# A change to a kernel

A Trainium2 kernel in raw Bass. Each change is traced through the code before it is run; then its result is given, and at the end why.

## The inputs

The reference program's inputs, by name, type and shape:

~~~text
x: float32 [8, 512, 256]
itok_B_0_7: int32 [8]
condB_tauraws: float32 [8]
cond_256: float32 [8, 64]
condB_bn2: float32 [8]
cond_1024: float32 [8, 256]
L0_cond_weight: float32 [8, 256, 256]
L0_cond_bias: float32 [8, 256]
L0_attn_Wq: float32 [256, 256]
L0_attn_Wk: float32 [256, 256]
L0_attn_Wv: float32 [256, 256]
L0_attn_Wo: float32 [256, 256]
L0_attn_G1: float32 [256, 16]
L0_attn_G2: float32 [16, 256]
L0_attn_gamma: float32 [256]
L0_attn_beta: float32 [256]
L0_attn_theta: float32 [16, 1, 16]
L0_cond2_tau_ctx: float32 []
L0_cond2_Wg: float32 [256, 512]
L0_cond2_bg: float32 [256]
L0_cond2_Wn1: float32 [64, 256]
L0_cond2_bn1: float32 [64]
L0_cond2_Wsoma: float32 [256, 256]
L0_cond2_bsoma: float32 [256]
L0_cond2_Wtemp: float32 [256, 256]
L0_cond2_btemp: float32 [256]
L0_cond2_Wout: float32 [256, 256]
L0_cond2_gamma: float32 [256]
L0_cond2_beta: float32 [256]
L0_ffn_w_gate: float32 [1024, 256]
L0_ffn_w_up: float32 [1024, 256]
L0_ffn_w_down: float32 [256, 1024]
~~~

## The kernel

This version passes the check below. Parts that the changes do not touch are left out, as marked.

~~~python
import concourse.bass as bass
from concourse import mybir
from contextlib import ExitStack
import numpy as np
NB, NT, CH = 8, 512, 256
NJ = 4
P = 128
NC, NU = NB * NJ, NB * 2
MAGIC = 12582912.0
WP = {}
_off = 0
for _n, _w in (("g1", 256), ("g2", 256), ("wo", 512), ("wg", 1024), ("wn1", 256), ("wsoma", 512), ("wtemp", 512),
# ... lines 13 to 25 left out
for _n, _w in (("ident", 128), ("mask", 128), ("diff", 32), ("low", 32), ("sub", 4), ("ncol", 4), ("tail", 1), ("pexp", 512)):
# ... lines 27 to 29 left out
PE_PERIOD = (
    ("mod", 1, -1), ("cond", 1, 1), ("ztr", 2, -5), ("gu", 2, -6), ("o", 2, 0), ("e", 2, 1), ("htr", 2, -7), ("ema", 2, -3),
    ("gtr", 2, -2), ("gtr", 2, -1), ("wo", 2, 0), ("gu", 2, -5), ("proj", 2, 2), ("dn", 2, -7), ("o", 2, 1), ("u", 1, -1),
    ("ttr", 1, -2), ("wo", 2, 1), ("temp", 1, -2), ("htr", 2, -6), ("proj", 2, 3), ("xtr", 2, 0), ("wout", 2, -4), ("wout", 2, -3),
    ("dn", 2, -6), ("qtr", 2, 2), ("xtr", 2, 1), ("ktr", 2, 2), ("ema", 2, -2), ("h1", 1, 0), ("soma", 1, 0), ("wsum", 1, 1),
    ("ktr", 2, 3), ("e", 2, 2), ("wg", 1, 0), ("qtr", 2, 3), ("ztr", 2, -4),
)
ACT_PERIOD = (
    ("blg", 1, -2), ("g", 2, -3), ("tk", 2, -5), ("fh", 2, -7), ("th", 2, 0), ("vg", 2, 0), ("ot", 2, -1), ("sin", 1, 0),
    ("tt", 1, -3), ("tp", 1, -3), ("th", 2, 1), ("hq", 2, -8), ("zc", 2, -6), ("tab", 1, 0), ("vg", 2, 1), ("zc", 2, -5),
    ("x1t", 2, -2), ("x1t", 2, -1), ("kT", 2, 0), ("qT", 2, 0), ("h1", 1, -1), ("tk", 2, -4), ("sm", 1, -1), ("kT", 2, 1),
    ("wgt", 1, -1), ("zq", 2, -6), ("qT", 2, 1), ("mt", 1, -1), ("tabs", 1, 0), ("yt", 1, 1), ("fh", 2, -6), ("zq", 2, -5),
    ("ot", 2, 0), ("hq", 2, -7), ("g", 2, -2),
)
DVE_PERIOD = (
    ("tab0", 1, 0), ("gt", 1, -2), ("ae", 1, -2), ("em", 2, -1), ("fr", 2, -8), ("og", 2, -2), ("fs", 2, -7), ("fin", 2, -9),
    ("sqk", 2, 0), ("on", 2, -2), ("fr", 2, -7), ("rq", 2, 0), ("og", 2, -1), ("tab1", 1, 0), ("ub", 1, -2), ("sg", 1, -3),
    ("rot", 1, 2), ("on", 2, -1), ("b4", 2, -4), ("sqk", 2, 1), ("rq", 2, 1), ("bn2", 1, -3), ("wred", 1, 0), ("fin", 2, -8),
    ("ctx", 1, -1), ("zn", 1, -3), ("quant", 1, 0), ("em", 2, 0), ("b4", 2, -3), ("tab2", 1, 0), ("fs", 2, -6), ("modv", 1, -1),
)
POOL_PERIOD = (
    ("xb", 2, -2), ("blend1", 1, -2), ("xb", 2, -1), ("rs", 2, -2), ("ml", 1, -2), ("hm", 2, -8), ("rk", 2, 0), ("x1", 2, -2),
# ... lines 52 to 58 stand in the diff
TAKES = {"gg": ("gg",), "wsum": ("wsum",), "cond": ("cond",), "proj": ("qk", "vg"), "qtr": ("qtr",), "ktr": ("ktr",),
         "e": ("e0", "e1", "e2", "e3"), "o": ("o",), "wo": ("wo",), "xtr": ("xtr",), "h1": ("h1",), "mod": ("mod",),
# ... lines 61 to 67 stand in the diff
        for job, a, b in period:
            n = a * k + b
            limit = LIMITS.get(job, a * NU)
            if 0 <= n < limit:
                yield job, n
class Once:
    def __init__(self, e):
        self.e, self.high = e, {}
    def wait_ge(self, sem, value):
        if value > self.high.get(sem, 0):
            self.high[sem] = value
            self.e.wait_ge(sem, value)
def build(nc, x, xT, condW, ids, wpack, wqkv, bpack, cpack, ffnw, out):
    f32, bf16, i32 = mybir.dt.float32, mybir.dt.bfloat16, mybir.dt.int32
    ALU = mybir.AluOpType
    ACT = mybir.ActivationFunctionType
    AX = mybir.AxisListType.X
    ctx = ExitStack()
    with ctx:
        def sb(name, shape, dt=f32):
            return ctx.enter_context(nc.sbuf_tensor(name, shape, dt))
        def sems(engine, names):
            return {n: ctx.enter_context(nc.semaphore(engine + "_" + n)) for n in names.split()}
# ... lines 91 to 94 left out
        IDS = sb("IDS", [1, NB], i32)
        WQ = sb("WQ", [P, 2, 1024])
        CS = sb("CS", [P, NJ, 512])
        L32 = sb("L32", [P, 2, 32])
        UBL = sb("UBL", [P, CH])
        END = sb("END", [P, 8])
        ENDS = sb("ENDS", [P, 4, 8])
        LA = sb("LA", [P, 16])
# ... lines 103 to 107 left out
        WS = sb("WS", [P, 8])
        X = sb("X", [P, NJ, CH])
# ... lines 110 to 126 left out
        X1 = sb("X1", [P, 3, NJ, CH])
# ... lines 128 to 132 left out
        MOD = sb("MOD", [P, 2, 2, 8])
        AE = sb("AE", [P, 2, 2, 32])
        MODT = sb("MODT", [P, 2, 16])
        ML = sb("ML", [P, 2, 8, 2, 32])
        G = sb("G", [P, 2, NJ, CH])
        UB = sb("UB", [P, 2, CH])
        B4 = sb("B4", [P, 2, 2, NJ, CH])
        TK = sb("TK", [P, 2, CH])
        TT = sb("TT", [P, 2, NT])
        SM = sb("SM", [P, 2, NT])
        TP = sb("TP", [P, 2, NT])
        BN2 = sb("BN2", [P, 4, 6])
        MV2 = sb("MV2", [P, 4, 2])
        RS2 = sb("RS2", [P, 4, 2])
        ZN = sb("ZN", [P, 4, CH])
        AM = sb("AM", [P, 8, 5])
        ZQ = sb("ZQ", [P, 4, CH], bf16)
        FT = sb("FT", [P, 2, 4])
        FH = sb("FH", [P, 1024])
        HP = sb("HP", [P, 2, 1024])
        X1S = X1[:, 1:3, :, :].rearrange("p a b c -> p (a b c)")
        STG = HP[:, :, :].rearrange("p a b -> p (a b)")
# ... lines 155 to 164 stand in the diff
                 "on ctx modv ae gt ub b4 sg bn2 mv2 z1 z2 z3 z4 z5 z6 zm f0 fs hp r1 r2 r3 r4 fq fin")
        g = sems("pool", "one ub0 v0 ex bl ml xb rk rs0 rs xg x1 rt0 rs2 hx hm")
        order = [(what, n) for job, n in jobs(PE_PERIOD, [("gg", 0)]) for what in TAKES.get(job, ())]
        place = {key: i for i, key in enumerate(order)}
        taken_out = {
            "gg": lambda n: (a["wgc"], 1), "wsum": lambda n: (v["ws1"], n + 1), "cond": lambda n: (a["yt"], n + 1), "qk": lambda n: (v["sqk"], n + 1),
            "vg": lambda n: (a["vg"], n + 1), "qtr": lambda n: (a["qT"], n + 1), "ktr": lambda n: (a["kT"], n + 1),
            "e0": lambda n: (v["em"], 4 * n + 1), "e1": lambda n: (v["em"], 4 * n + 2),
            "e2": lambda n: (v["em"], 4 * n + 3), "e3": lambda n: (v["em"], 4 * n + 4),
            "o": lambda n: (a["ot"], n + 1), "wo": lambda n: (v["og"], n + 1), "xtr": lambda n: (a["x1t"], n + 1),
            "h1": lambda n: (a["h1"], n + 1), "mod": lambda n: (a["mt"], n + 1), "wg": lambda n: (a["wgt"], n + 1),
            "soma": lambda n: (a["sm"], n + 1), "gtr": lambda n: (a["g"], n + 1), "u": lambda n: (v["ub"], n + 1),
            "ema": lambda n: (a["tk"], n + 1), "ttr": lambda n: (a["tt"], n + 1),
            "temp": lambda n: (a["tp"], n + 1), "wout": lambda n: (a["zc"], n + 1), "ztr": lambda n: (a["zq"], n + 1),
            "g0": lambda n: (v["fs"], 2 * n + 1), "p0": lambda n: (v["hp"], 2 * n + 1),
            "g1": lambda n: (v["fs"], 2 * n + 2), "p1": lambda n: (v["hp"], 2 * n + 2),
            "t0": lambda n: (a["hq"], 2 * n + 1), "t1": lambda n: (a["hq"], 2 * n + 2), "dn": lambda n: (v["fin"], n + 1),
        }
        def bank(what, n):
            return banks[place[what, n] % RING]
        def emptied(what, n):
            i = place[what, n] - RING
# ... lines 187 to 196 left out
        BL = B4[:, 1, :, :, :].rearrange("p i s c -> p (i s c)")
        bl = BL.rearrange("p (d c) -> p d c", d=8)
        blc = BL.rearrange("p (d c) -> p c d", d=8)
        BLG = W[:, 0:512].rearrange("p (i c) -> p i c", i=2)
        MX = FH[:, 256:512]
# ... lines 202 to 209 left out
            return bass.AP(q.tensor, q.offset, [list(q.ap[0]), [64, 8], [48, 2], [1, 16]])
        def vgroup(s, i):
            q = V[:, s, 128 * i:128 * i + 1]
            return bass.AP(q.tensor, q.offset, [list(q.ap[0]), [64, 2], [48, 2], [1, 16]])
        def states(c):
            return 3 * (c // 4) + min(c % 4 + 1, 3)
        block = ctx.enter_context(nc.Block())
        @block.sync
        def _(e0):
            e = Once(e0)
            def load(b):
                e.wait_ge(d["ids"], 16)
                e.wait_ge(a["yt"], 2 * b)
                r = e0.value_load(IDS[0:1, b:b + 1], min_val=0, max_val=NB - 1)
                e0.dma_start(CW[:, :], condW[bass.ds(r, 1), :, :].rearrange("a p n -> (a p) n")).then_inc(d["cw"], 16)
                e0.dma_start(XT[:, :, :], xT[b]).then_inc(d["xt"], 16)
            def xin(c):
                b, j = c // 4, c % 4
                e.wait_ge(g["x1"], c - 3)
# ... lines 229 to 256 stand in the diff
                if n == 2:
                    e.wait_ge(v["fw"], 2)
                e0.dma_start(FSTG[n][:, :], ffnw[n]).then_inc(d[f"ff{n}"], 16)
            e0.dma_start(IDS[:, :], ids).then_inc(d["ids"], 16)
            load(0)
            e0.dma_start(W[:, 0:512], wpack[:, 0:512]).then_inc(d["g12"], 16)
            e0.dma_start(WQ[:, :, 0:768], wqkv).then_inc(d["wq"], 16)
            e0.dma_start(W[:, 512:], wpack[:, 512:]).then_inc(d["wpk"], 16)
            e0.dma_start(B[:, BP["ga"][0]:], bpack[BP["ga"][0]:BPN].partition_broadcast(P)).then_inc(d["bgb"], 16)
            e0.dma_start(BL[:, :], bpack[BLEND].partition_broadcast(P)).then_inc(d["blb"], 16)
            for job, n in jobs(SP_PERIOD):
                if job == "load":
                    if n and n % 2 == 0:
                        load(n // 2)
                elif job == "xin":
                    xin(n)
                elif job == "st":
                    st(n)
                elif job == "ffw":
# ... lines 276 to 287 stand in the diff
            def mm(o, l, r, start=True, stop=True):
                return e0.matmul(o, l, r, start=start, stop=stop, skip_group_check=True)
            def tr(o, i):
                return e0.transpose(o, i, ident)
            def gg(n):
                e.wait_ge(d["g12"], 16)
                g1, g2 = w_("g1")[0:16, :], w_("g2")[0:16, :]
                bk = bank("gg", 0)
                for k in range(2):
                    m = mm(bk[:, k * 256:(k + 1) * 256], g1[:, k * P:(k + 1) * P], g2)
                m.then_inc(t["gg"], 1)
            def cond(u):
                b, tok = u // 2, slice(u % 2 * CH, u % 2 * CH + CH)
                e.wait_ge(d["cw"], 16 * (b + 1))
                e.wait_ge(d["xt"], 16 * (b + 1))
                e.wait_ge(*emptied("cond", u))
                bk = bank("cond", u)
                for o in range(2):
                    for h in range(2):
                        m = mm(bk[:, o * CH:(o + 1) * CH], CW[:, h * 256 + o * P:h * 256 + (o + 1) * P], XT[:, h, tok], h == 0, h == 1)
                m.then_inc(t["cond"], 1)
            def proj(c):
                cols = slice(c % 4 * P, (c % 4 + 1) * P)
                e.wait_ge(a["yt"], c // 2 + 1)
                e.wait_ge(d["wq"], 16)
# ... lines 313 to 319 left out
            def qtr(c):
                e.wait_ge(d["cpk"], 16)
                e.wait_ge(v["rq"], c + 1)
# ... lines 323 to 332 left out
            def energies(c):
# ... lines 334 to 343 left out
                if j < NJ - 1:
                    e.wait_ge(a["vg"], c + 1)
                    if c:
                        e.wait_ge(v["ss"], states(c - 1))
# ... lines 348 to 350 left out
            def outs(c):
                j, s = c % 4, c % 2
                e.wait_ge(v["em"], 4 * (c + 1))
                e.wait_ge(a["vg"], c + 1)
                if j:
                    e.wait_ge(v["ss"], states(c - 1))
# ... lines 357 to 377 left out
            def xtr(c):
                e.wait_ge(g["x1"], c + 1)
                e.wait_ge(*emptied("xtr", c))
                for i in range(2):
                    m = tr(bank("xtr", c)[:, i * P:(i + 1) * P], X1[:, c // 4 % 3, c % 4, i * P:(i + 1) * P])
                m.then_inc(t["xtr"], 1)
            def h1(u):
                k, tok = u // 2 % 2, slice(u % 2 * CH, u % 2 * CH + CH)
                e.wait_ge(a["x1t"], 2 * u + 2)
                e.wait_ge(*emptied("h1", u))
                wn1 = w_("wn1").rearrange("p (k n) -> p k n", k=2)
                for h in range(2):
                    m = mm(bank("h1", u)[:, 0:CH], wn1[:, h, :], X1T[:, k, h, tok], h == 0, h == 1)
                m.then_inc(t["h1"], 1)
# ... lines 392 to 400 left out
            def mod(u):
                e.wait_ge(a["h1"], u + 1)
                e.wait_ge(*emptied("mod", u))
                e.wait_ge(v["h1"], 1)
# ... lines 405 to 424 left out
            def ends(u):
# ... lines 426 to 429 left out
                for q in range(2):
                    j = 2 * i + q
                    m = mm(bank("u", u)[32 * j:32 * j + 32, 0:256], AE[:, i, q, :], G[:, b % 2, j, :])
                m.then_inc(t["u"], 1)
            def ema(c):
# ... lines 435 to 437 left out
                e.wait_ge(v["px"], 1)
                e.wait_ge(*emptied("ema", c))
                bk = bank("ema", c)
                for i in range(2):
                    for q in range(4):
                        mm(bk[32 * q:32 * q + 32, 0:256], ML[:, u % 2, 2 * q + s, i, :], B4[:, s, i, q, :], i == 0, False)
                e.wait_ge(v["ub"], u + 1)
                mm(bk[:, 0:256], PX[:, j * P:(j + 1) * P], UB[:, c // 4 % 2, :], False, True).then_inc(t["ema"], 1)
# ... lines 446 to 475 left out
            def gu(c):
                e.wait_ge(a["zq"], c + 1)
                e.wait_ge(v["fw"], 2)
# ... lines 479 to 493 left out
            def dn(c):
                e.wait_ge(a["hq"], 2 * c + 2)
                e.wait_ge(v["fw"], 3)
# ... lines 497 to 501 left out
            def wsum(n):
                e.wait_ge(v["wsm"], n + 1)
                e.wait_ge(g["one"], 1)
                e.wait_ge(*emptied("wsum", n))
                mm(bank("wsum", n)[:, 0:1], ONES[:, :].to_broadcast([P, P]), WS[:, n:n + 1]).then_inc(t["wsum"], 1)
            does = {"gg": gg, "cond": cond, "proj": proj, "qtr": qtr, "ktr": ktr, "e": energies, "o": outs, "wo": wo, "xtr": xtr,
                    "h1": h1, "soma": soma, "mod": mod, "wg": wg, "gtr": gtr, "u": ends, "ema": ema, "ttr": ttr, "temp": temp,
                    "wout": wout, "ztr": ztr, "gu": gu, "htr": htr, "dn": dn, "wsum": wsum}
            for job, n in jobs(PE_PERIOD, [("gg", 0)]):
                does[job](n)
        @block.scalar
        def _(e0):
# ... lines 514 to 516 left out
            def sin(n):
                for cs, red in ((0, RED), (1, RED2)):
                    e.wait_ge(v["red"], cs + 1)
                    dst = CS[:, :, :].rearrange("p j (h c d) -> p j h c d", h=16, c=2)[:, :, :, cs, :]
                    m = af(dst, red.rearrange("p (j h d) -> p j h d", j=NJ, h=16), ACT.Sin)
                m.then_inc(a["sin"], 1)
            def tab(n):
                e.wait_ge(v["p1"], 1)
                p1, p2 = FH[:, 0:16], FH[:, 16:32]
                af(p2, p1, ACT.Exp, scale=-1.0).then_inc(a["p2"], 1)
                e.wait_ge(a["p2"], 1)
                af(p1, p2, ACT.Ln, bias=1.0).then_inc(a["sp"], 1)
                e.wait_ge(g["ex"], 1)
                af(bl, bl, ACT.Exp).then_inc(a["ex"], 1)
            def tabs(n):
                e.wait_ge(v["la"], 1)
                e.wait_ge(d["cpk"], 16)
                af(ALC[:, :], LA[:, 8:9], ACT.Exp)
                for i in range(2):
                    af(L32[:, i, :], c_("diff"), ACT.Exp, scale=LA[:, 10 + i:11 + i])
                af(END[:, :], LA[:, 0:8], ACT.Exp, scale=c_("tail"))
                af(FH[:, 512:1024], PX, ACT.Exp, scale=LA[:, 9:10]).then_inc(a["tab"], 1)
            def blg(n):
                e.wait_ge(g["bl"], 1)
                for r in range(4):
                    af(BLG[32 * r:32 * r + 32, :, :], bl[32 * r:32 * r + 32, 2 * r:2 * r + 2, :], ACT.Copy).then_inc(a["blg"], 1)
# ... lines 543 to 549 left out
            def th(c):
                e.wait_ge(t["proj"], 2 * c + 1)
                e.wait_ge(v["rq"], c - 1)
                e.wait_ge(g["rk"], c - 1)
                af(TH[:, c % 2, :], bank("qk", c)[:, :], ACT.Tanh, scale=0.5).then_inc(a["th"], 1)
            def vg(c):
                e.wait_ge(t["proj"], 2 * c + 2)
                e.wait_ge(v["og"], c - 2)
# ... lines 558 to 579 left out
            def h1(u):
                e.wait_ge(t["h1"], u + 1)
                e.wait_ge(t["mod"], u - 1)
                af(H1[0:64, u % 2 * CH:u % 2 * CH + CH], bank("h1", u)[0:64, 0:CH], ACT.Gelu, bias=w_("bn1")[0:64, :]).then_inc(a["h1"], 1)
            def mt(u):
                m = slice(16 * (u % 2), 16 * (u % 2) + 16)
                e.wait_ge(t["mod"], u + 1)
                e.wait_ge(v["modv"], u - 1)
                af(MT[:, m], bank("mod", u)[:, m], ACT.Tanh, scale=0.5).then_inc(a["mt"], 1)
            def wgt(u):
                tok = slice(u % 2 * CH, u % 2 * CH + CH)
                e.wait_ge(t["wg"], u + 1)
                e.wait_ge(v["hb"], 1)
                e.wait_ge(t["gtr"], 2 * u - 2)
                for o in range(2):
                    m = af(WGT[:, o, tok], bank("wg", u)[:, o * CH:(o + 1) * CH], ACT.Tanh, bias=HB[:, o:o + 1], scale=0.5)
                m.then_inc(a["wgt"], 1)
            def sm(u):
                tok = slice(u % 2 * CH, u % 2 * CH + CH)
                e.wait_ge(t["soma"], u + 1)
                e.wait_ge(v["sg"], u - 1)
                for o in range(2):
                    m = af(SM[:, o, tok], bank("soma", u)[:, o * CH:(o + 1) * CH], ACT.Gelu, bias=w_("bsoma")[:, o:o + 1])
                m.then_inc(a["sm"], 1)
            def gg(c):
# ... lines 605 to 611 stand in the diff
                e.wait_ge(t["ttr"], c // 2)
                af(TK[:, c % 2, :], bank("ema", c)[:, 0:256], ACT.Copy).then_inc(a["tk"], 1)
            def tt(u):
                e.wait_ge(t["ttr"], u + 1)
                e.wait_ge(t["temp"], u - 1)
                af(TT[:, :, u % 2 * CH:u % 2 * CH + CH], bank("ttr", u)[:, :].rearrange("p (k n) -> p k n", k=2), ACT.Copy).then_inc(a["tt"], 1)
            def tp(u):
                tok = slice(u % 2 * CH, u % 2 * CH + CH)
                e.wait_ge(t["temp"], u + 1)
                e.wait_ge(v["hb"], 1)
                e.wait_ge(t["wout"], 2 * u - 2)
                for o in range(2):
                    m = af(TP[:, o, tok], bank("temp", u)[:, o * CH:(o + 1) * CH], ACT.Tanh, bias=HB[:, 4 + o:5 + o], scale=0.5)
                m.then_inc(a["tp"], 1)
            def zc(c):
                e.wait_ge(t["wout"], c + 1)
                e.wait_ge(t["ztr"], c - 3)
                af(ZN[:, c % 4, :], bank("wout", c)[:, 0:256], ACT.Copy).then_inc(a["zc"], 1)
            def zq(c):
                e.wait_ge(t["ztr"], c + 1)
                e.wait_ge(t["gu"], 2 * (c - 3))
                af(ZQ[:, c % 4, :], bank("ztr", c)[:, 0:256], ACT.Copy, bias=-MAGIC).then_inc(a["zq"], 1)
# ... lines 634 to 648 left out
            does = {"sin": sin, "tab": tab, "tabs": tabs, "yt": yt, "th": th, "vg": vg, "qT": qT, "kT": kT, "ot": ot, "x1t": x1t, "h1": h1, "mt": mt,
                    "wgt": wgt, "sm": sm, "g": gg, "tk": tk, "tt": tt, "blg": blg, "tp": tp, "zc": zc, "zq": zq, "fh": fh, "hq": hq}
            for job, n in jobs(ACT_PERIOD):
                does[job](n)
        @block.vector
        def _(e0):
# ... lines 655 to 657 left out
            def ts(o, x, s1, op0, s2=None, op1=None):
                return e0.tensor_scalar(o, x, s1, None, op0) if op1 is None else e0.tensor_scalar(o, x, s1, s2, op0, op1)
            def stt(o, x, s, y, op0, op1):
                return e0.scalar_tensor_tensor(o, x, s, y, op0, op1)
            def red(o, x, op, absolute=False):
                return e0.tensor_reduce(o, x, AX, op, apply_absolute_value=absolute)
            def rot(n):
                e.wait_ge(d["thb"], 16)
                e.wait_ge(d["cpk"], 16)
                for j in range(NJ):
                    m = ts(ANG[:, j * 256:(j + 1) * 256], b_("theta"), c_("ncol")[:, j:j + 1], ALU.mult)
                m.then_inc(v["rot"], 1)
                e.wait_ge(v["rot"], 1)
                for cs, r, off in ((0, RED, 0.25), (1, RED2, 0.0)):
                    k = 1 + 6 * cs
                    ts(RND, ANG, 1.0 / TWO_PI, ALU.mult, off, ALU.add).then_inc(v["rot"], 1)
                    e.wait_ge(v["rot"], k + 1)
                    ts(RND, RND, MAGIC, ALU.add, MAGIC, ALU.subtract).then_inc(v["rot"], 1)
                    e.wait_ge(v["rot"], k + 2)
                    stt(r, RND, -c1, ANG, ALU.mult, ALU.add).then_inc(v["rot"], 1)
                    e.wait_ge(v["rot"], k + 3)
                    stt(r, RND, -c2, r, ALU.mult, ALU.add).then_inc(v["rot"], 1)
                    e.wait_ge(v["rot"], k + 4)
                    stt(r, RND, -c3, r, ALU.mult, ALU.add).then_inc(v["rot"], 1)
                    e.wait_ge(v["rot"], k + 5)
                    ts(r, r, off * TWO_PI, ALU.add, 3.1415925, ALU.min).then_inc(v["rot"], 1)
                    e.wait_ge(v["rot"], k + 6)
                    ts(r, r, -3.1415925, ALU.max).then_inc(v["red"], 1)
            def tab0(n):
                e.wait_ge(d["wpk"], 16)
                ts(HB[:, :], W[:, WP["bg"][0]:WP["bg"][0] + 6], 0.5, ALU.mult).then_inc(v["hb"], 1)
                e0.memset(LA[:, :], 0.0).then_inc(v["la0"], 1)
                e.wait_ge(v["la0"], 1)
                e0.tensor_copy(LA[:, 0:9], b_("tau")).then_inc(v["la1"], 1)
                e0.tensor_copy(LA[:, 9:12], W[:, WP["taurow"][0]:WP["taurep"][1]]).then_inc(v["la1"], 1)
                e.wait_ge(v["la1"], 2)
                stt(FH[:, 0:16], LA[:, :], -1.0, LA[:, :], ALU.mult, ALU.max).then_inc(v["p1"], 1)
                e.wait_ge(d["blb"], 16)
                red(MX[:, :], blc, ALU.max).then_inc(v["mx"], 1)
            def tab1(n):
                e.wait_ge(a["sp"], 1)
                stt(LA[:, :], LA[:, :], 0.0, FH[:, 0:16], ALU.max, ALU.add).then_inc(v["la3"], 1)
                e.wait_ge(v["la3"], 1)
                ts(LA[:, :], LA[:, :], -1.0, ALU.mult).then_inc(v["la"], 1)
            def tab2(n):
                e.wait_ge(a["ex"], 1)
                red(MX[:, :], blc, ALU.add).then_inc(v["mx1"], 1)
                e.wait_ge(v["mx1"], 1)
                e0.reciprocal(MX[:, :], MX[:, :]).then_inc(v["mx2"], 1)
                e.wait_ge(a["tab"], 1)
                tt(L32[:, :, :], L32[:, :, :], c_("low").unsqueeze(1).to_broadcast([P, 2, 32]), ALU.mult)
                tt(ENDS[:, :, :], END[:, :].unsqueeze(1).to_broadcast([P, 4, 8]), c_("sub").unsqueeze(2).to_broadcast([P, 4, 8]), ALU.mult)
                stt(PX, PX, 1.0, FH[:, 512:1024], ALU.min, ALU.mult).then_inc(v["px"], 1)
            def wred(n):
                e.wait_ge(d[f"ff{n}"], 16)
                red(WS[:, n:n + 1], FSTG[n][:, :], ALU.add, True).then_inc(v["wsm"], 1)
            def quant(n):
                s = FSTG[n]
                e.wait_ge(t["wsum"], n + 1)
                ts(WS[:, n:n + 1], bank("wsum", n)[:, 0:1], 1.0 / 262144, ALU.mult, 1e-5, ALU.max).then_inc(v["ws1"], 1)
                e.wait_ge(v["ws1"], n + 1)
                e0.reciprocal(WS[:, 3 + n:4 + n], WS[:, n:n + 1]).then_inc(v["ws2"], 1)
                e.wait_ge(v["ws2"], n + 1)
                ts(s[:, :], s[:, :], WS[:, 3 + n:4 + n], ALU.mult, MAGIC, ALU.add).then_inc(v["wq1"], 1)
                e.wait_ge(v["wq1"], n + 1)
                ts(s[:, :], s[:, :], MAGIC + 1, ALU.min, MAGIC - 1, ALU.max).then_inc(v["wq2"], 1)
                e.wait_ge(v["wq2"], n + 1)
                ts(FW[:, n, :], s[:, :], MAGIC, ALU.subtract).then_inc(v["fw"], 1)
                if n == 1:
                    stt(WS[:, 6:7], WS[:, 0:1], 0.5, WS[:, 1:2], ALU.mult, ALU.mult)
                    ts(WS[:, 7:8], WS[:, 0:1], 0.5, ALU.mult).then_inc(v["wsx"], 1)
            def sqk(c):
                e.wait_ge(a["th"], c + 1)
                s = TH[:, c % 2, :]
                stt(s, s, 1.0, bank("qk", c)[:, :], ALU.add, ALU.mult).then_inc(v["sqk"], 1)
            def rq(c):
                e.wait_ge(v["sqk"], c + 1)
                e.wait_ge(a["sin"], 1)
                e.wait_ge(t["qtr"], c - 1)
                q = TH[:, c % 2, 0:256].rearrange("p (h d) -> p h d", h=16)
                tt(QP[:, c % 2, :].rearrange("p (h c d) -> p h c d", h=16, c=2), q.unsqueeze(2).to_broadcast([P, 16, 2, 16]),
                   CS[:, c % 4, :].rearrange("p (h c d) -> p h c d", h=16, c=2), ALU.mult).then_inc(v["rq"], 1)
            def em(c):
                e.wait_ge(t["e"], c + 1)
                e.wait_ge(t["o"], c)
                for i in range(4):
                    tt(EB[:, i, :, :], bank(f"e{i}", c)[:, :].rearrange("p (g n) -> p g n", g=4),
                       mask.unsqueeze(1).to_broadcast([P, 4, P]), ALU.mult).then_inc(v["em"], 1)
                if c % 4 < NJ - 1:
                    e.wait_ge(t["smm"], states(c))
                    tt(SS[:, c % 2, :].rearrange("p (i a n) -> p i a n", i=4, a=4), SB[:, 0:256].rearrange("p (i a n) -> p i a n", i=4, a=4),
                       c_("sub").unsqueeze(1).unsqueeze(3).to_broadcast([P, 4, 4, 16]), ALU.mult).then_inc(v["ss"], 1)
            def og(c):
                s = c % 2
                e.wait_ge(t["wo"], c + 1)
                e.wait_ge(g["x1"], c - 1)
                stt(OG[:, s, :], TG[:, c % 3, :], 1.0, bank("wo", c)[:, 0:256], ALU.add, ALU.mult).then_inc(v["og"], 1)
                e.wait_ge(v["og"], c + 1)
                e0.bn_stats(BN[:, s, :], OG[:, s, :]).then_inc(v["bn"], 1)
                e.wait_ge(v["bn"], c + 1)
                e0.bn_aggr(MV[:, s, :], BN[:, s, :]).then_inc(v["mv"], 1)
            def on(c):
                s = c % 2
                e.wait_ge(g["rs"], c + 1)
                ts(OG[:, s, :], OG[:, s, :], MV[:, s, 0:1], ALU.subtract, RS[:, s, 1:2], ALU.mult).then_inc(v["on"], 1)
            def scan(u):
                k, i, tok = u // 2 % 2, u % 2, slice(u % 2 * CH, u % 2 * CH + CH)
                e.wait_ge(a["x1t"], 2 * u + 2)
                e.wait_ge(t["wg"], u - 1)
                e.wait_ge(a["tab"], 1)
                for h in range(2):
                    if i:
                        e.wait_ge(v["ctx"], 2 * u)
                    e0.tensor_tensor_scan(CT[:, h, tok], ALC[:, 0:1].to_broadcast([P, CH]), X1T[:, k, h, tok],
                                          CT[:, h, CH - 1:CH] if i else 0.0, ALU.mult, ALU.add).then_inc(v["ctx"], 1)
# ... lines 773 to 779 stand in the diff
                e.wait_ge(v["modv"], u + 1)
                e.wait_ge(v["px"], 1)
                e.wait_ge(t["u"], u - 1)
                tt(AE[:, i, :, :].rearrange("p j (s d) -> p j s d", s=4), MOD[:, i, :, :].unsqueeze(2).to_broadcast([P, 2, 4, 8]),
                   ENDS[:, :, :].unsqueeze(1).to_broadcast([P, 2, 4, 8]), ALU.mult).then_inc(v["ae"], 1)
            def gt(u):
                k, tok = u // 2 % 2, slice(u % 2 * CH, u % 2 * CH + CH)
                e.wait_ge(a["wgt"], u + 1)
                stt(WGT[:, :, tok], WGT[:, :, tok], 1.0, X1T[:, k, :, tok], ALU.add, ALU.mult).then_inc(v["gt"], 1)
# ... lines 789 to 801 stand in the diff
            def sg(u):
                tok = slice(u % 2 * CH, u % 2 * CH + CH)
                e.wait_ge(a["tp"], u + 1)
                e.wait_ge(a["sm"], u + 1)
                stt(TP[:, :, tok], TP[:, :, tok], 1.0, SM[:, :, tok], ALU.add, ALU.mult).then_inc(v["sg"], 1)
            def bn2(u):
                for c in (2 * u, 2 * u + 1):
                    e.wait_ge(a["zc"], c + 1)
                    e0.bn_stats(BN2[:, c % 4, :], ZN[:, c % 4, :]).then_inc(v["bn2"], 1)
                for c in (2 * u, 2 * u + 1):
                    e.wait_ge(v["bn2"], c + 1)
                    e0.bn_aggr(MV2[:, c % 4, :], BN2[:, c % 4, :]).then_inc(v["mv2"], 1)
            def zn(u):
                pair = [(c, ZN[:, c % 4, :], AM[:, c % 8, :]) for c in (2 * u, 2 * u + 1)]
                for c, z, m in pair:
                    e.wait_ge(g["rs2"], c + 1)
                    ts(z, z, MV2[:, c % 4, 0:1], ALU.subtract, RS2[:, c % 4, 1:2], ALU.mult).then_inc(v["z1"], 1)
                for c, z, m in pair:
                    e.wait_ge(v["z1"], c + 1)
                    tt(z, z, b_("gc"), ALU.mult).then_inc(v["z2"], 1)
                for c, z, m in pair:
                    e.wait_ge(v["z2"], c + 1)
                    tt(z, z, b_("bc"), ALU.add).then_inc(v["z3"], 1)
                for c, z, m in pair:
                    e.wait_ge(v["z3"], c + 1)
                    red(m[:, 0:1], z, ALU.max, True).then_inc(v["z4"], 1)
                for c, z, m in pair:
                    e.wait_ge(v["z4"], c + 1)
                    ts(m[:, 1:2], m[:, 0:1], 1e-5, ALU.max, 1.0 / 127, ALU.mult).then_inc(v["z5"], 1)
                for c, z, m in pair:
                    e.wait_ge(v["z5"], c + 1)
                    e0.reciprocal(m[:, 2:3], m[:, 1:2]).then_inc(v["z6"], 1)
                e.wait_ge(v["wsx"], 1)
                for c, z, m in pair:
                    tt(m[:, 4:5], m[:, 1:2], WS[:, 7:8], ALU.mult).then_inc(v["f0"], 1)
                for c, z, m in pair:
                    e.wait_ge(v["z6"], c + 1)
                    ts(z, z, m[:, 2:3], ALU.mult, MAGIC, ALU.add).then_inc(v["zm"], 1)
                for c, z, m in pair:
                    stt(m[:, 3:4], m[:, 1:2], m[:, 1:2], WS[:, 6:7], ALU.mult, ALU.mult).then_inc(v["r1"], 1)
            def fs(c):
                s = c % 2
                e.wait_ge(v["fw"], 3)
                for n in range(2):
                    cols = slice(n * 512, (n + 1) * 512)
                    e.wait_ge(a["fh"], 2 * c + n + 1)
                    stt(FH[:, cols], FH[:, cols], 1.0, bank(f"g{n}", c)[:, :], ALU.add, ALU.mult).then_inc(v["fs"], 1)
# ... lines 849 to 851 left out
            def fr(c):
# ... lines 853 to 856 left out
                red(f[:, 0:1], HP[:, s, :], ALU.max, True).then_inc(v["r2"], 1)
                e.wait_ge(v["r2"], c + 1)
                e.wait_ge(v["r1"], c + 1)
                ts(f[:, 1:2], f[:, 0:1], m[:, 3:4], ALU.mult, 1e-5, ALU.max).then_inc(v["r3"], 1)
                e.wait_ge(v["r3"], c + 1)
                e0.reciprocal(f[:, 2:3], f[:, 1:2]).then_inc(v["r4"], 1)
                ts(f[:, 3:4], f[:, 1:2], WS[:, 2:3], ALU.mult, 1.0 / 127, ALU.mult)
                e.wait_ge(v["r4"], c + 1)
                ts(f[:, 2:3], f[:, 2:3], m[:, 3:4], ALU.mult, 127.0, ALU.mult).then_inc(v["fq"], 1)
            def fin(c):
                e.wait_ge(t["dn"], c + 1)
                e.wait_ge(v["fq"], c + 1)
                r = X1[:, c // 4 % 3, c % 4, :]
                stt(r, bank("dn", c)[:, 0:256], FT[:, c % 2, 3:4], r, ALU.mult, ALU.add).then_inc(v["fin"], 1)
            e0.memset(H1[64:65, :], 1.0).then_inc(v["h1"], 1)
            e0.memset(EPS[:, 0:1], 64e-5)
            e0.memset(EPS[:, 1:2], 4e-5)
            e0.memset(EPS[:, 2:3], -0.5).then_inc(v["eps"], 1)
            e.wait_ge(d["cpk"], 16)
            e0.tensor_copy(IDB[:, :], ident).then_inc(v["idb"], 1)
            does = {"rot": rot, "tab0": tab0, "tab1": tab1, "tab2": tab2, "wred": wred, "quant": quant, "sqk": sqk, "rq": rq, "em": em, "og": og,
                    "on": on, "ctx": scan, "modv": modv, "ae": ae, "gt": gt, "ub": ub, "b4": b4, "sg": sg, "bn2": bn2, "zn": zn, "fs": fs, "fr": fr, "fin": fin}
            for job, n in jobs(DVE_PERIOD):
                does[job](n)
        @block.gpsimd
        def _(e0):
# ... lines 883 to 885 left out
            def rk(c):
                e.wait_ge(v["sqk"], c + 1)
                e.wait_ge(a["sin"], 1)
                e.wait_ge(t["o"], c - 1)
                k = TH[:, c % 2, 256:512].rearrange("p (h d) -> p h d", h=16)
                tt(KP[:, c % 2, :].rearrange("p (h c d) -> p h c d", h=16, c=2), k.unsqueeze(2).to_broadcast([P, 16, 2, 16]),
                   CS[:, c % 4, :].rearrange("p (h c d) -> p h c d", h=16, c=2), ALU.mult).then_inc(g["rk"], 1)
            def xb(c):
                j = c % 4
                e.wait_ge(d[f"x{j}"], 16 * (c // 4 + 1))
                e.wait_ge(d["bgb"], 16)
                tt(X[:, j, :], X[:, j, :], b_("ba"), ALU.add).then_inc(g["xb"], 1)
            def rs(c):
                s = c % 2
                e.wait_ge(v["mv"], c + 1)
                e.wait_ge(v["eps"], 1)
                e.wait_ge(v["on"], c - 1)
                e0.tensor_scalar(RS[:, s, 0:1], MV[:, s, 1:2], EPS[:, 0:1], None, ALU.add).then_inc(g["rs0"], 1)
                e.wait_ge(g["rs0"], c + 1)
                tt(RS[:, s, 1:2], RS[:, s, 0:1], EPS[:, 2:3], ALU.pow).then_inc(g["rs"], 1)
            def x1(c):
                b, j, s = c // 4, c % 4, c % 2
                e.wait_ge(v["on"], c + 1)
# ... lines 909 to 915 stand in the diff
            def rs2(c):
                s = c % 4
                e.wait_ge(v["mv2"], c + 1)
                e.wait_ge(v["z1"], c - 3)
                e0.tensor_scalar(RS2[:, s, 0:1], MV2[:, s, 1:2], EPS[:, 1:2], None, ALU.add).then_inc(g["rt0"], 1)
                e.wait_ge(g["rt0"], c + 1)
                tt(RS2[:, s, 1:2], RS2[:, s, 0:1], EPS[:, 2:3], ALU.pow).then_inc(g["rs2"], 1)
            def hm(c):
                s = c % 2
                e.wait_ge(v["fq"], c + 1)
                e0.tensor_scalar(HP[:, s, :], HP[:, s, :], FT[:, s, 2:3], MAGIC, ALU.mult, ALU.add).then_inc(g["hx"], 1)
                e.wait_ge(g["hx"], c + 1)
                e.wait_ge(t["htr"], 2 * c)
# ... lines 929 to 935 stand in the diff
                   MODT[:, s, :].rearrange("p (q i) -> p q i", q=8).unsqueeze(3).to_broadcast([P, 8, 2, 32]), ALU.mult).then_inc(g["ml"], 1)
            def blend0(n):
                e.wait_ge(v["mx"], 1)
                tt(bl, bl, MX[:, :].unsqueeze(1).to_broadcast([P, 8, CH]), ALU.subtract).then_inc(g["ex"], 1)
            def blend1(n):
                e.wait_ge(v["mx2"], 1)
                tt(bl, bl, MX[:, :].unsqueeze(1).to_broadcast([P, 8, CH]), ALU.mult).then_inc(g["bl"], 1)
            e0.memset(ONES[:, :], 1.0).then_inc(g["one"], 1)
            e0.memset(UB[:, :, :], 0.0).then_inc(g["ub0"], 1)
            e0.memset(V[:, :, :], 0.0).then_inc(g["v0"], 1)
            does = {"rk": rk, "xb": xb, "rs": rs, "x1": x1, "rs2": rs2, "hm": hm, "blend0": blend0, "blend1": blend1, "ml": ml}
            for job, n in jobs(POOL_PERIOD):
                does[job](n)
def _cols(a, k):
    a = np.asarray(a)
    return np.ascontiguousarray(a.reshape(k, P, -1).transpose(1, 0, 2).reshape(P, -1))
def _pad(a):
    a = np.asarray(a)
    o = np.zeros((P, a.shape[1]), a.dtype)
    o[:a.shape[0]] = a
    return o
def _wide(a):
    o = np.zeros((a.shape[0], P), a.dtype)
    o[:, :a.shape[1]] = a
    return o
def _constants():
    p, f = np.arange(P)[:, None], np.arange(P)[None, :]
    tok = np.arange(512)[None, :]
    parts = {
        "ident": np.eye(P), "mask": (f >= p) * 1.0, "diff": np.maximum(f[:, :32] - p % 32, 0), "low": (f[:, :32] >= p % 32) * 1.0,
        "sub": (p // 32 == f[:, :4]) * 1.0,
# ... lines 967 to 969 left out
def kernel(**inputs):
# ... lines 971 to 1003 left out
    args = [nc.dram_tensor(n, v.shape, _mybir.dt.from_np(v.dtype), kind="ExternalInput").ap() for n, v in arrays.items()]
    o = nc.dram_tensor("out", (8, 4, P, 256), _mybir.dt.float32, kind="ExternalOutput").ap()
# ... lines 1006 to 1008 left out
~~~

## The check

Each version is built for the chip and then run in the instruction-level simulator with its race detector on. The run must end, and the outputs must be finite and agree with the reference within bounds. A version can fail by a data race, a semaphore race, a deadlock, NaN or inf, wrong values, a read of memory that it has not written, or a refusal by the build. The simulator fills memory that was never written with NaN and refuses most reads of bytes that still belong to an earlier tile. The race detector takes semaphore waits and drains, with what follows from them, as order. Queue order serves between TensorE's matmuls and transposes, except in the row-tile case below; on another engine it does not order a compute instruction's write after an earlier compute instruction's read, whatever the distance. It also counts as data races, when nothing orders them, two engines on one PSUM bank and 32-partition quadrant, reads included; two matmuls from different row tiles of one tiling mode into one bank and quadrant; and two Pool instructions in which different Q7 cores both read or both write the same 16 partitions, the cores being counted from each operand's start partition. A wait on an engine's compute instruction covers its earlier compute instructions. Most reads of SBUF or PSUM bytes last written under another tensor's name are refused, padding included.

## Change 1, to the kernel above

~~~diff
--- before.py
+++ after.py
@@ -52,7 +52,7 @@
     ("rs", 2, -1), ("x1", 2, -1), ("hm", 2, -7), ("rk", 2, 1), ("rs2", 2, -6), ("blend0", 1, 2), ("rs2", 2, -5),
 )
 SP_PERIOD = (
-    ("ubl", 1, 0), ("st", 2, -11), ("xin", 2, 5), ("modt", 1, 0), ("load", 1, 3), ("st", 2, -10), ("ffw", 1, 3), ("g4", 1, 0),
+    ("uw", 1, 0), ("ubl", 1, 0), ("st", 2, -11), ("xin", 2, 5), ("mw", 1, 0), ("mr", 1, 0), ("load", 1, 3), ("st", 2, -10), ("ffw", 1, 3), ("gw", 2, 0), ("gw", 2, 1), ("gr", 2, 0), ("gr", 2, 1),
     ("xin", 2, 6),
 )
 PERIODS = range(-3, NU + 6)
@@ -61,7 +61,7 @@
          "wg": ("wg",), "soma": ("soma",), "gtr": ("gtr",), "u": ("u",), "ema": ("ema",), "ttr": ("ttr",), "temp": ("temp",), "wout": ("wout",),
          "ztr": ("ztr",), "gu": ("g0", "p0", "g1", "p1"), "htr": ("t0", "t1"), "dn": ("dn",)}
 RING = 7
-LIMITS = {"sin": 1, "blg": 1, "rot": 1, "tab": 1, "tabs": 1, "tab0": 1, "tab1": 1, "tab2": 1, "blend0": 1, "blend1": 1, "ubl": 1, "wred": 3, "wsum": 3, "quant": 3, "ffw": 3}
+LIMITS = {"sin": 1, "blg": 1, "rot": 1, "tab": 1, "tabs": 1, "tab0": 1, "tab1": 1, "tab2": 1, "blend0": 1, "blend1": 1, "uw": 1, "ubl": 1, "wred": 3, "wsum": 3, "quant": 3, "ffw": 3}
 def jobs(period, first=()):
     yield from first
     for k in PERIODS:
@@ -155,10 +155,13 @@
         HM = sb("HM", [P, 1024], bf16)
         IDB = sb("IDB", [P, P], bf16)
         HQ = sb("HQ", [P, 2, 1024], bf16)
+        GS = nc.dram_tensor("g_rows", (2, 32, NJ, CH), f32, kind="Internal").ap()
+        MS = nc.dram_tensor("mod_rows", (2, 2, NJ, 32, 4, 2), f32, kind="Internal").ap()
+        US = nc.dram_tensor("blend_rows", (8, CH), f32, kind="Internal").ap()
         banks = [ctx.enter_context(nc.psum_tensor(f"ps{i}", [P, 512], f32)) for i in range(8)]
         SB = banks[7]
         d = sems("dma", "ids cpk thb g12 wq wpk bgb blb ubl xt cw" + "".join(f" ff{i}" for i in range(3))
-                 + "".join(f" x{j}" for j in range(NJ)) + "".join(f" st{i}" for i in range(12)) + " mt0 mt1 g4")
+                 + "".join(f" x{j}" for j in range(NJ)) + "".join(f" st{i}" for i in range(3)) + " uw mw0 mw1 mr0 mr1 gw0 gw1 gr0 gr1")
         t = sems("pe", "gg wsum cond proj qtr ktr e smm o wo xtr h1 mod wg soma gtr u ema ttr temp wout ztr gu htr dn")
         a = sems("act", "wgc sin p2 sp tab ex yt th vg qT kT ot x1t h1 mt wgt sm g tk tt tp zc blg zq fh hq")
         v = sems("dve", "h1 idb eps rot red hb la0 la1 p1 la3 la px mx mx1 mx2 wsm ws1 ws2 wq1 wq2 fw wsx sqk rq em ss og bn mv "
@@ -229,28 +232,37 @@
                 e0.dma_start(X[:, j, :], x[b, :, j, :]).then_inc(d[f"x{j}"], 16)
             def st(c):
                 e.wait_ge(v["fin"], c + 1)
-                e0.dma_start(out[c // 4, c % 4], X1[:, c // 4 % 3, c % 4, :]).then_inc(d[f"st{c % 12}"], 16)
+                e0.dma_start(out[c // 4, c % 4], X1[:, c // 4 % 3, c % 4, :]).then_inc(d[f"st{c // 4 % 3}"], 16)
+            def uw(n):
+                e.wait_ge(g["bl"], 1)
+                e0.dma_start(US, BL[0:1, :].rearrange("p (d c) -> p d c", d=8)).then_inc(d["uw"], 16)
             def ubl(n):
-                e.wait_ge(g["bl"], 1)
-                for j in range(16):
-                    e0.dma_start(UBL[8 * j:8 * j + 8, :], BL[0:1, :].rearrange("p (d c) -> p d c", d=8)).then_inc(d["ubl"], 16)
-            def g4(u):
-                j = 2 * (u % 2)
-                e.wait_ge(a["g"], 2 * u + 2)
-                e.wait_ge(t["ema"], 2 * u)
+                e.wait_ge(d["uw"], 16)
+                e0.dma_start(UBL[:, :], US.unsqueeze(0).to_broadcast([16, 8, CH])).then_inc(d["ubl"], 16)
+            def gw(c):
+                s = c % 2
+                e.wait_ge(a["g"], c + 1)
+                e.wait_ge(d[f"gr{s}"], 16 * (c // 2))
+                e0.dma_start(GS[s].rearrange("i q c -> q i c"), G[:, c // 4 % 2, c % 4, :]).then_inc(d[f"gw{s}"], 16)
+            def gr(c):
+                s = c % 2
+                e.wait_ge(t["ema"], c - 1)
                 e.wait_ge(a["blg"], 4)
-                e.wait_ge(d["ubl"], 256)
-                for sub in range(4):
-                    for r in range(4):
-                        e0.dma_start(B4[32 * r:32 * r + 32, :, 0, sub, :], G[32 * sub:32 * sub + 32, u // 2 % 2, j:j + 2, :]).then_inc(d["g4"], 16)
-            def modt(u):
+                e.wait_ge(d["ubl"], 16)
+                e.wait_ge(d[f"gw{s}"], 16 * (c // 2 + 1))
+                e0.dma_start(B4[:, s, 0, :, :].rearrange("p q c -> p (q c)"), GS[s].rearrange("i q c -> i (q c)").unsqueeze(0).to_broadcast([4, 32, NJ * CH])).then_inc(d[f"gr{s}"], 16)
+            def mw(u):
                 s = u % 2
                 e.wait_ge(v["modv"], u + 1)
+                e.wait_ge(d[f"mr{s}"], 64 * (u // 2))
+                e0.dma_start(MS[s].rearrange("j q i r n -> (q i) j (r n)"), MOD[:, s, :, :]).then_inc(d[f"mw{s}"], 16)
+            def mr(u):
+                s = u % 2
                 e.wait_ge(g["ml"], u - 1)
-                for sub in range(4):
-                    for r in range(4):
-                        e0.dma_start(MODT[32 * r:32 * r + 32, s, 4 * sub:4 * sub + 4].rearrange("p (j i) -> p j i", j=2),
-                                     MOD[32 * sub:32 * sub + 32, s, :, 2 * r:2 * r + 2]).then_inc(d[f"mt{s}"], 16)
+                e.wait_ge(d[f"mw{s}"], 16 * (u // 2 + 1))
+                for r in range(4):
+                    e0.dma_start(MODT[32 * r:32 * r + 32, s, :].rearrange("p (m n) -> p m n", n=2),
+                                 MS[s, :, :, :, r, :].rearrange("j q i n -> i (j q) n")).then_inc(d[f"mr{s}"], 16)
             def ffw(n):
                 if n == 1:
                     e.wait_ge(v["red"], 2)
@@ -276,12 +288,18 @@
                     ffw(n)
                 elif job == "ubl":
                     ubl(n)
-                elif job == "modt":
-                    modt(n)
-                elif job == "g4":
-                    g4(n)
-            for i in range(12):
-                e.wait_ge(d[f"st{i}"], 16 * len(range(i, NC, 12)))
+                elif job == "uw":
+                    uw(n)
+                elif job == "gw":
+                    gw(n)
+                elif job == "gr":
+                    gr(n)
+                elif job == "mw":
+                    mw(n)
+                elif job == "mr":
+                    mr(n)
+            for i in range(3):
+                e.wait_ge(d[f"st{i}"], 64 * len(range(i, NB, 3)))
         @block.tensor
         def _(e0):
             e = Once(e0)
@@ -605,7 +623,7 @@
                 u = c // 2
                 e.wait_ge(t["gtr"], c + 1)
                 e.wait_ge(t["u"], u - 3)
-                e.wait_ge(d["g4"], 256 * (u - 3))
+                e.wait_ge(d[f"gw{c % 2}"], 16 * (c // 2 - 3))
                 af(G[:, c // 4 % 2, c % 4, :], bank("gtr", c)[:, 0:256], ACT.Copy).then_inc(a["g"], 1)
             def tk(c):
                 e.wait_ge(t["ema"], c + 1)
@@ -773,7 +791,7 @@
             def modv(u):
                 i = u % 2
                 e.wait_ge(a["mt"], u + 1)
-                e.wait_ge(d[f"mt{i}"], 256 * (u // 2))
+                e.wait_ge(d[f"mw{i}"], 16 * (u // 2))
                 ts(MOD[:, i, :, :], MT[:, 16 * i:16 * i + 16].rearrange("p (j d) -> p j d", j=2), 0.25, ALU.mult, 0.5, ALU.add).then_inc(v["modv"], 1)
             def ae(u):
                 i = u % 2
@@ -789,13 +807,13 @@
             def ub(u):
                 rows = slice(64 * (u % 2), 64 * (u % 2) + 64)
                 e.wait_ge(t["u"], u + 1)
-                e.wait_ge(d["ubl"], 256)
+                e.wait_ge(d["ubl"], 16)
                 e.wait_ge(g["ub0"], 1)
                 e.wait_ge(t["ema"], 2 * u)
                 tt(UB[rows, u // 2 % 2, :], bank("u", u)[rows, 0:256], UBL[rows, :], ALU.mult).then_inc(v["ub"], 1)
             def b4(c):
                 s = c % 2
-                e.wait_ge(d["g4"], 256 * (c // 2 + 1))
+                e.wait_ge(d[f"gr{s}"], 16 * (c // 2 + 1))
                 for i in (1, 0):
                     m = tt(B4[:, s, i, :, :], B4[:, s, 0, :, :], BLG[:, i, :].unsqueeze(1).to_broadcast([P, NJ, CH]), ALU.mult)
                 m.then_inc(v["b4"], 1)
@@ -909,7 +927,7 @@
                 tt(OG[:, s, :], OG[:, s, :], b_("ga"), ALU.mult).then_inc(g["xg"], 1)
                 e.wait_ge(g["xg"], c + 1)
                 e.wait_ge(g["xb"], c + 1)
-                e.wait_ge(d[f"st{c % 12}"], 16 * (c // 12))
+                e.wait_ge(d[f"st{b % 3}"], 64 * (b // 3))
                 if 4 <= c < 12:
                     e.wait_ge(v["fw"], 1)
                 tt(X1[:, b % 3, j, :], OG[:, s, :], X[:, j, :], ALU.add).then_inc(g["x1"], 1)
@@ -929,7 +947,7 @@
                 e0.tensor_scalar(HM[:, :], HP[:, s, :], -MAGIC, 1.0, ALU.add, ALU.mult).then_inc(g["hm"], 1)
             def ml(u):
                 s = u % 2
-                e.wait_ge(d[f"mt{s}"], 256 * (u // 2 + 1))
+                e.wait_ge(d[f"mr{s}"], 64 * (u // 2 + 1))
                 e.wait_ge(v["px"], 1)
                 e.wait_ge(t["ema"], 2 * u - 2)
                 tt(ML[:, s, :, :, :], L32[:, :, :].unsqueeze(1).to_broadcast([P, 8, 2, 32]),
~~~

### Trace

1. The diff, hunk by hunk.
- SP_PERIOD: `modt`, `g4` replaced by `uw`, `mw`, `mr`, two `gw`, two `gr`. LIMITS gains `uw: 1`.
- Allocation: DRAM `GS` (2,32,4,256), `MS` (2,2,4,32,4,2), `US` (8,256). Semaphores: `st` 12 to 3; `mt0 mt1 g4` replaced by nine names.
- SP bodies: `st`, `uw`, `ubl`, `gw`, `gr`, `mw`, `mr`, touching UBL, G, B4, MOD, MODT. The dispatch and the final waits follow.
- ACT `g`: waits on `gw{c%2}`. DVE `modv`, `ub`, `b4`: waits on `mw`, `ubl`, `gr`.
- Pool `x1`: `st{b % 3}` at `64 * (b // 3)`. Pool `ml`: `mr{s}` at 64 per pair.

2. Semaphore budget. Removed: 12+3 = 15. Added: 3+9 = 12. The total falls, so the 256 limit in the Trainium skill's overview is no nearer. No SBUF is added.

3. Can `st` counts mix? Batch b adds 4×16 = 64 to `st{b%3}`. For c=12 (b=3), `x1` waits for 64 on st0, reachable only with all four stores of batch 0. Stores of batch 3 wait for `fin`, which follows `x1` of that batch, so they cannot fill the count early. At the end: i=0 has b=0,3,6 and waits 192; i=1 has 1,4,7 and waits 192; i=2 has 2,5 and waits 128. All are exact. This closes on `e.wait_ge(v["fin"], c + 1)`.

4. `uw` and `ubl`. `uw(0)` waits `g["bl"]` 1, then writes all of US from BL partition 0: 8×256 elements. `ubl` waits `uw` 16 and reads US, so the DRAM bytes are written before they are read; the DMA page requires exactly this full completion wait. The destination is 128×256 = 32768 elements and the source 16×8×256 = 32768. UBL row 8a+d takes US row d, as the old loop of 16 copies gave. The zero-step dimension is on the source, which that page permits. `ub` waits for 16, the full count of one DMA.

5. Does `gr(1)` overwrite BL while something still reads it? BL is `B4[:, 1, ...]`. `gr` waits `a["blg"]` 4 and `d["ubl"]` 16. The latter DMA was issued after SP saw `uw` 16, so both readers are finished. `b4(1)` writes the second half of BL only after `gr1` reaches 16. Closed.

6. The data of the `gw`/`gr` pair. `GS[s].rearrange("i q c -> q i c")` receives G partition 32q+i at GS[s,i,q,:]. `gr` reads [4,32,1024] into `B4[:, s, 0]`, so B4[32r+i, s, 0, q, :] = G[32q+i, batch, c%4, :]. The old copy wrote B4[32r+i, s, 0, sub, :] from G[32sub+i, batch, j+s, :]. Equal. SBUF keeps dimension 0 as its partition dimension; the split dimensions lie on the DRAM side.

7. `gw`/`gr` counts. c=0: `gw` waits gr0 ≥ 0, `gr` waits gw0 ≥ 16. c=2: `gw` waits gr0 ≥ 16, then `gr` waits gw0 ≥ 32 and ema ≥ 1, which is ema(0), the former reader of B4 slot 0. c=31: `gw` waits gr1 ≥ 240 and `gr` waits gw1 ≥ 256 and ema ≥ 30. At most one DMA per semaphore is in flight. `b4(c)` waits `gr{s}` 16*(c//2+1), and through SP inherits the ema wait for its write of `B4[:, s, 1]`. Closed.

8. G reuse: the slot of chunk c was last used by c-8. gw(c-8) brings its semaphore to 16*((c-8)//2+1) = 16*(c//2-3), the value in `g`. For c=8 that is 16, for c=31 it is 192. The unchanged `t["u"]` wait covers the PE reader.

9. Could SP block in a cycle? At period k, `mw(k)` waits `modv`, `mr(k)` waits `ml(k-2)`, `gw` waits for `a["g"]` up to 2k+2, and `gr` waits for ema up to 2k. The old `modt` and `g4` held the same engine waits at the same places. The added waits are on DMAs issued earlier on SP (mw before mr, gw before gr, and c-2 before c). No new cycle is formed.

10. `mw`/`mr` order. mw(2) waits mr0 ≥ 64, after all four reads of MS[0]; mr(2) waits mw0 ≥ 32 and ml ≥ 1. `modv(2)` waits mw0 ≥ 16, so the DMA read of MOD slot 0 is over. `ae` also reads MOD on DVE; its write-after-read against `modv` needs DVE waits in between. ae(0) runs at k=2 and modv(2) at k=3, and self-waits such as `e.wait_ge(v["og"], c + 1)` in `og` lie between and cover it. `ml(0)` waits mr0 ≥ 64, `ml(15)` waits mr1 ≥ 512 = 8×64. Order is sound.

11. The data of `mw`. Axes of MS[s] are j=2, q=4, i=32, r=4, n=2, with strides 1024, 256, 8, 2, 1. `(q i)` merges since 256 = 32×8, and `(r n)` merges to 8. Thus MS[s,j,q,i,r,n] = MOD[32q+i, s, j, 2r+n]. All 2048 elements are written.

12. The data of `mr`. Source `"j q i n -> i (j q) n"` has shape [32,8,2]; `(j q)` merges since 1024 = 4×256, so it is legal. The destination is `"p (m n) -> p m n"`. Therefore m = 4j+q, and MODT[32r+i, s, 8j+2q+n] = MOD[32q+i, s, j, 2r+n].

13. Is this the old order? The removed copy used `MODT[32 * r:..., s, 4 * sub:4 * sub + 4].rearrange("p (j i) -> p j i", j=2)`, placing the value at 4*sub+2*j+n, hence m = 2*sub+j. New m is 4j+q. The two agree only at (j,q) = (0,0), m=0, and (1,3), m=7. For (0,1): old m=2, new m=1. For (1,0): old 1, new 4.

14. Does a consumer change with it? `ml` views MODT as `"p (q i) -> p q i", q=8` and writes ML's eight entries in that same order; only its wait is edited. `ema` takes `ML[:, u % 2, 2 * q + s, i, :]` against `B4[:, s, i, q, :]`, with s=c%2 the chunk in the pair and q the 32-row group. That is the old m = 2q+j, and no hunk touches it. For c=0, q=1 it reads m=2, which now holds j=0, q=2: the modulation of token rows 64-95 applied to rows 32-63. For q=2 it reads m=4, holding j=1, q=0: another chunk's. Six of eight entries are misplaced in every pair.

15. Could the error vanish? MOD is `0.25 * tanh + 0.5` of a token-dependent projection, so rows differ, between 0.25 and 0.75. `ends` uses the correctly ordered MOD through AE, so carried states and in-group sums also disagree. The wrong sum goes through TK, ttr, temp, wout and the quantized FFN into `out`. All values stay finite and were written. Only the check's bounds, which are not printed, could hide it.

16. Weighing. Semaphore counts, DRAM write-before-read and buffer reuse all close. The fault certain on every schedule is the `(j q)` order in `mr` against `2 * q + s` in `ema`. The build has no visible reason to refuse the shapes, and nothing stops the run, so the forecast is a completed run with finite but wrong outputs.

Verdict before the run: it gives wrong values (chance of passing: 5 in 100).

### Result

The version deadlocked.

~~~text
DeadlockException: Deadlock detected!
simulate(): machine quiescent with 18 timeline(s) still parked — deadlock:
  core 0 I-2309: parked on SemWait { wait: SyncWait { sync_type: semaphore, id: 247, ant_name: Some("pool_x1"), wait_mode: sem_ge_imm, wait_value: Some(13), wait_reg: None }, receive_overhead_ns: 29 }
  core 0 I-298: parked on SemWait { wait: SyncWait { sync_type: semaphore, id: 247, ant_name: Some("pool_x1"), wait_mode: sem_ge_imm, wait_value: Some(13), wait_reg: None }, receive_overhead_ns: 0 }
  core 0 I-5791: parked on SemWait { wait: SyncWait { sync_type: semaphore, id: 150, ant_name: Some("pe_wout"), wait_mode: sem_ge_imm, wait_value: Some(9), wait_reg: None }, receive_overhead_ns: 8 }
  core 0 I-7668: parked on SemWait { wait: SyncWait { sync_type: semaphore, id: 245, ant_name: Some("pool_rs"), wait_mode: sem_ge_imm, wait_value: Some(14), wait_reg: None }, receive_overhead_ns: 7 }
[cut]
~~~

## Trying a fix

Both timelines parked on pool_x1 at 13 lack x1(12): `xtr(12)` waits for c+1, `xin(16)` for c-3. The change makes x1(12) wait for st0 at 64, hence stores 0 to 3. SP issues xin(16) at k=5, but st(2) at k=6 and st(3) at k=7: a cycle. pool_rs 14 is on(13), behind x1(12); pe_wout 9 is zc(8), likely downstream. The message is cut. Moving xin would not do: gw(12) at k=6 also needs x1(12). Only store c-12 may be required while `xin` stays where it is. Three semaphores suffice by c % 3: same-semaphore st(c-9) follows gw(c), whose `a["g"]` wait follows x1(c)'s wait through gtr and xtr. Separately, steps 13 and 14 found the MODT order; indexing ML by 4*s+q matches it and retains the mergeable DMA.

~~~diff
--- before.py
+++ after.py
@@ -233,5 +233,5 @@
             def st(c):
                 e.wait_ge(v["fin"], c + 1)
-                e0.dma_start(out[c // 4, c % 4], X1[:, c // 4 % 3, c % 4, :]).then_inc(d[f"st{c // 4 % 3}"], 16)
+                e0.dma_start(out[c // 4, c % 4], X1[:, c // 4 % 3, c % 4, :]).then_inc(d[f"st{c % 3}"], 16)
             def uw(n):
                 e.wait_ge(g["bl"], 1)
@@ -300,5 +300,5 @@
                     mr(n)
             for i in range(3):
-                e.wait_ge(d[f"st{i}"], 64 * len(range(i, NB, 3)))
+                e.wait_ge(d[f"st{i}"], 16 * len(range(i, NC, 3)))
         @block.tensor
         def _(e0):
@@ -459,5 +459,5 @@
                 for i in range(2):
                     for q in range(4):
-                        mm(bk[32 * q:32 * q + 32, 0:256], ML[:, u % 2, 2 * q + s, i, :], B4[:, s, i, q, :], i == 0, False)
+                        mm(bk[32 * q:32 * q + 32, 0:256], ML[:, u % 2, 4 * s + q, i, :], B4[:, s, i, q, :], i == 0, False)
                 e.wait_ge(v["ub"], u + 1)
                 mm(bk[:, 0:256], PX[:, j * P:(j + 1) * P], UB[:, c // 4 % 2, :], False, True).then_inc(t["ema"], 1)
@@ -928,5 +928,5 @@
                 e.wait_ge(g["xg"], c + 1)
                 e.wait_ge(g["xb"], c + 1)
-                e.wait_ge(d[f"st{b % 3}"], 64 * (b // 3))
+                e.wait_ge(d[f"st{c % 3}"], 16 * (c // 3 - 3))
                 if 4 <= c < 12:
                     e.wait_ge(v["fw"], 1)
~~~

x1(12) now needs only st(0), issued at k=5 before xin(16), so the cycle is gone. For every c, the count 16*(c//3-3) ends at store c-12, and the next same-semaphore store, c-9, is ordered after the wait. Final totals are 176, 176 and 160. No semaphore is added. ML's entry 4*s+q matches `mr`. Remaining risk: a left-out ML reader, or a fault in the DRAM copies that the deadlock hid. Chance of passing: 85 in 100.

The patched version passed the check.

The pass confirms that the circular wait is gone; the patched version was not run on a chip. The patch cures it and gives up only the per-batch grouping, keeping three store semaphores; they now rely on SP passing a wait that follows `x1(c)` before it issues `st(c - 9)`, such as that of `gw(c)`, and for c up to 27 also that of `xin(c + 4)`. "Only store c-12 may be required" holds, with `xin` where it is and for c up to 27, as a bound on later stores; earlier ones may be required too: `x1(15)` waits `st0` ≥ 32, so stores 0 and 3. No run tested the `ema` hunk alone; the layout of `mr` was another place.

## Why change 1 failed

A sequencer parked on a semaphore issues nothing behind it, so a wait may not need work that stands later in the same queue behind a wait on its own result. The rule comes from the code. A chip would hang too; the Trainium skill's debugging page lists an unsatisfiable set of semaphore waits as a cause of kernel hangs (not run). In the passing kernel the first reused slot needed one store, which SP had issued before it parked.

The trace in hindsight. Step 3 closed `st` on counts alone: `reachable only with all four stores of batch 0` was never placed against SP's own order. Step 9 then claimed `No new cycle is formed` after looking only at the new DMA jobs, leaving out `x1`, `st` and `xin`. Writing out `("st", 2, -11)`, `("st", 2, -10)` and `("xin", 2, 6)` for k=5 to 7 would have shown the cycle.

Steps 13 and 14 named a second fault, the `(j q)` order in `mr` against `2 * q + s` in `ema`. The index arithmetic holds on recount, and the patched version mends it. The first run stopped before any output was compared, and the second had both mends, so neither shows that the mismatch would exceed the check. Step 16's "buffer reuse all close" and "nothing stops the run" were false.

To carry over. When per-item completion semaphores are merged into one per group, find where the group's last item is issued in that queue's order, and check that no earlier wait on the queue depends on the consumer of the whole group.
